# A change to a kernel

A Trainium2 kernel in raw Bass. Each change is traced through the code before it is run; then its result is given, and at the end why.

## The inputs

From the reference program:

~~~python
kernel_name = 'mk_macaron_d2_jaxref_r8_fcd4b0'
~~~

The reference program's inputs, by name, type and shape:

~~~text
L0_attn_x: float32 [16, 256, 128]
L0_attn_Wq: float32 [256, 128]
L0_attn_bq: float32 [256]
L0_attn_Wk: float32 [256, 128]
L0_attn_bk: float32 [256]
L0_attn_Wv: float32 [128, 128]
L0_attn_bv: float32 [128]
L0_attn_Wo: float32 [128, 128]
L0_attn_bo: float32 [128]
L0_attn_head_norm_w: float32 [16, 8]
L0_attn_lq1: float32 [16, 8]
L0_attn_lk1: float32 [16, 8]
L0_attn_lq2: float32 [16, 8]
L0_attn_lk2: float32 [16, 8]
L0_ffn_router_w: float32 [8, 128]
L0_ffn_experts_bias: float32 [8]
L0_ffn_w1: float32 [8, 128, 256]
L0_ffn_w3: float32 [8, 128, 256]
L0_ffn_w2: float32 [8, 256, 128]
L0_ffn_sw1: float32 [1, 128, 256]
L0_ffn_sw3: float32 [1, 128, 256]
L0_ffn_sw2: float32 [1, 256, 128]
L1_attn_q_w: float32 [128, 128]
L1_attn_k_w: float32 [128, 128]
L1_attn_v_w: float32 [128, 128]
L1_attn_o_w: float32 [128, 128]
L1_attn_cs_w1: float32 [32, 128]
L1_attn_cs_b1: float32 [32]
L1_attn_cs_w2: float32 [16, 32]
L1_attn_cs_b2: float32 [16]
L1_attn_decay_params: float32 [16, 8]
L1_ffn_ln_gamma: float32 [128]
L1_ffn_ln_beta: float32 [128]
L1_ffn_fc1_q: int32 [128, 512]
L1_ffn_fc1_scales: float32 [1, 512]
L1_ffn_fc1_bias: float32 [512]
L1_ffn_fc2_q: int32 [512, 128]
L1_ffn_fc2_scales: float32 [4, 128]
L1_ffn_fc2_bias: float32 [128]
~~~

## The kernel

This version passes the check below. Parts that the changes do not touch are left out, as marked.

~~~python
from contextlib import ExitStack
import numpy as np
import concourse.bass as bass
from concourse import mybir
F32 = mybir.dt.float32
F32R = mybir.dt.float32r
F16 = mybir.dt.float16
BF16 = mybir.dt.bfloat16
I32 = mybir.dt.int32
ALU = mybir.AluOpType
ACT = mybir.ActivationFunctionType
AX = mybir.AxisListType
P = 128
TG = 4
GN = TG * P
# ... lines 16 to 18 left out
SLOT = 256
# ... lines 20 to 28 left out
        self.engine, self.sem, self.n = engine, sem, 0
# ... lines 30 to 42 left out
    def sem(self, name):
        sem = self.nc.alloc_semaphore(f"{self.prefix}_{name}")
        self.sems.append(sem)
        return sem
# ... lines 47 to 50 left out
def wait_apart(engine, sem, value, made):
    if not isinstance(value, int):
        value = engine.compute_val(value)
        engine.wait_ge(made, 1)
    engine.wait_ge(sem, value)
class Steps:
    def __init__(self, engine, sem, per_round):
        self.engine, self.sem, self.per_round = engine, sem, per_round
    def begin(self, g):
        self.g, self.k = g, 0
    def __call__(self, instruction, apart=None):
# ... lines 62 to 70 left out
class ExpertWeights:
    def __init__(self, nc, ctx, w, tiles):
        self.w = w
        D, E = w["router_T"].shape
        NE, H = E + 1, w["w1"].shape[2]
        NC = H // P
        nm = Names(nc, ctx, "exp")
# ... lines 78 to 100 left out
        self.before = nm.sb("before", [P, P], F32)
# ... lines 102 to 118 left out
def sorted_moe(nc, tag, x, ident, neghalf, made, ew, first_layer, fetched_here, x_in=None, later=None, deq=None, ahead=0, fetch=None, begin=None):
# ... lines 120 to 164 left out
    with ExitStack() as ctx:
        nm = Names(nc, ctx, tag)
# ... lines 167 to 379 left out
        def _(a):
            def split_high(e):
                a.wait_ge(up_in[e], 32)
                nc.scalar.activation(ew.up_hi[:, e], up[:, e], ACT.Copy).then_inc(up_hi_done, 1)
            def normalise(g):
                a.wait_ge(shift_ready, g - ahead + 1)
                if g - ahead >= 2:
                    a.wait_ge(xn_lo, g - 1)
                for t in range(TG):
                    n = g * TG + t
                    last = nc.scalar.activation(xn[:, g % 2, t], x[:, n], ACT.Identity, bias=shift[:, n:n + 1], scale=rstd[:, n:n + 1])
                last.then_inc(xn_ready, 1)
            def high(g):
                a.wait_ge(xn_ready, g - ahead + 1)
                nc.scalar.activation(xh_of(g)[:, :, 0:P], xn[:, g % 2], ACT.Copy).then_inc(xn_hi, 1)
            def keep_xT(g):
                a.wait_ge(xT_in_psum, g - ahead + 1)
                nc.scalar.activation(xT[:, g].rearrange("p a n -> p (a n)"), t_ps[:, g % 2], ACT.Copy).then_inc(xT_ready, 1)
# ... lines 398 to 407 left out
            def shared_high(g):
                for c in range(NC):
# ... lines 410 to 413 left out
                    nc.scalar.activation(h_hi[:, n % HR], h[:, c], ACT.Copy).then_inc(s_hi, 1)
# ... lines 415 to 419 left out
            def item_high(i):
# ... lines 421 to 423 left out
                nc.scalar.activation(h_hi[:, i % HR], h[:, i % 2], ACT.Copy).then_inc(hi_ready, 1)
            def keep_y(s):
# ... lines 426 to 429 left out
                nc.scalar.activation(y_sb[:, s % YR].rearrange("p j d -> p (j d)"), o_ps[:, i % 2, 0:J * P], ACT.Copy).then_inc(y_ready, 1)
            order = [E] + list(range(E)) if first_layer else []
            if begin:
                a.wait_ge(made, 1)
# ... lines 434 to 471 left out
        def _(dve):
# ... lines 473 to 560 left out
            def split_down(part):
                dve.wait_ge(down_in, 32)
                step(nc.vector.tensor_copy(ew.down_hi[:, part], down[:, part]))
                nc.vector.tensor_tensor(ew.down_lo[:, part], down[:, part], ew.down_hi[:, part], ALU.subtract).then_inc(down_split, 1)
# ... lines 565 to 594 left out
            def dequantize():
                q1, q2, s1, s2, cols = later.q1, later.q2, later.s1, later.s2, later.cols
# ... lines 597 to 599 left out
                nc.vector.tensor_scalar(w1g[:], w1[:], cols[:, 0:1], None, ALU.mult).then_inc(deq_own, 1)
# ... lines 601 to 606 left out
                nc.vector.tensor_tensor(deq.bias1[:], b_ps[:, 0:deq.NC], cols[:, 2:2 + deq.NC], ALU.add).then_inc(bias1_ready, 1)
# ... lines 608 to 757 left out
        def _(pe):
# ... lines 759 to 767 left out
            def router_product(g):
# ... lines 769 to 771 left out
                for t in range(TG):
                    cols = slice(t * P, (t + 1) * P)
# ... lines 774 to 790 left out
            def shared_up(g):
                for c in range(NC):
                    n = g * NC + c
                    for which, ps, done in ((0, g_ps, s_g), (1, u_ps, s_u)):
                        if n >= 2:
                            pe.wait_ge(s_act if which == 0 else s_h, n - 1)
                        cols = slice(c * P, (c + 1) * P)
# ... lines 798 to 800 left out
            def shared_down(g):
# ... lines 802 to 804 left out
                for t in range(TG):
                    n = 0
                    cols = slice(t * P, (t + 1) * P)
# ... lines 808 to 859 left out
            def half_down(k):
# ... lines 861 to 863 left out
                for j in range(J):
                    n = 0
                    for c in range(NC):
                        cols = slice(c * SLOT + j * P, c * SLOT + (j + 1) * P)
# ... lines 868 to 872 left out
            def expert_down(s):
# ... lines 874 to 877 left out
                for j in range(J):
                    n = 0
                    for c in range(NC):
                        cols = slice(c * SLOT + j * P, c * SLOT + (j + 1) * P)
# ... lines 882 to 955 left out
        nm = Names(nc, ctx, "fetched")
# ... lines 957 to 960 left out
class DiffWeights:
    def __init__(self, nc, ctx, w):
        self.w = w
        nm = Names(nc, ctx, "later")
        D, QKV = w["wqkv"].shape
        HD = w["rope_cos"].shape[2]
# ... lines 967 to 988 left out
class LastWeights:
# ... lines 990 to 992 left out
        NF, (D, CS) = w["wv_f"].shape[0], w["cs_w1T"].shape
        nm = Names(nc, ctx, "last")
# ... lines 995 to 998 left out
        self.cols = nm.sb("cols", [P, 2 + F // P], F32)
# ... lines 1000 to 1008 left out
    def load(self, sp):
# ... lines 1010 to 1014 left out
        sp.dma_start(self.cols[:], w["ffn1_cols"]).then_inc(self.ffn_in, 16)
# ... lines 1016 to 1027 left out
        nm = Names(nc, ctx, "deq")
# ... lines 1029 to 1039 left out
        nm = Names(nc, ctx, "next")
# ... lines 1041 to 1051 left out
def quantized_ffn(nc, tag, x, ident, neghalf, made, w, out_tiles=None, stored=None, ew=None, fetch=None, following=None):
    NC = w.NC
    NG = x.shape[1] // TG - 1
    with ExitStack() as ctx:
        nm = Names(nc, ctx, tag)
# ... lines 1057 to 1139 left out
        def _(a):
            def high(g):
# ... lines 1142 to 1144 left out
                nc.scalar.activation(hT_hi[:, g % 2], t_ps[:], ACT.Copy).then_inc(hT_hi_ready, 1)
# ... lines 1146 to 1150 left out
            def keep_x(g):
                a.wait_ge(keep_ready, g + 1)
                a.wait_ge(hn_ready, g + 1)
                for t in range(TG):
                    xt = x[:, g * TG + t]
# ... lines 1156 to 1167 left out
        def _(dve):
# ... lines 1169 to 1201 left out
            def normalise(g):
                dve.wait_ge(r01_ready, g + 1)
                if g >= 1:
                    dve.wait_ge(hT_in_psum, g)
                for t in range(TG):
                    last = nc.vector.tensor_scalar(hn[:, t], x[:, g * TG + t], mv[:, g % 2, t, 0:1], r01[:, g % 2, t:t + 1],
                                                   ALU.subtract, ALU.mult)
                last.then_inc(hn_ready, 1)
# ... lines 1210 to 1224 left out
            def following_var(g):
                if following is None or not 0 <= g < following.done:
                    return
                tiles = slice(g * TG, (g + 1) * TG)
# ... lines 1229 to 1235 left out
            def following_shift(g):
                if following is None or not 0 <= g < following.done:
                    return
                tiles = slice(g * TG, (g + 1) * TG)
# ... lines 1240 to 1243 left out
            normalise(0)
# ... lines 1245 to 1252 left out
            for g in range(NG):
                if g + 1 < NG:
                    normalise(g + 1)
# ... lines 1256 to 1277 left out
        def _(pe):
# ... lines 1279 to 1285 left out
            def up(g, c):
# ... lines 1287 to 1291 left out
                for i, (wt, ht) in enumerate(parts):
                    last = nc.tensor.matmul(y_ps[:, c], wt[:, c * P:(c + 1) * P], ht[:, g % 2], start=(i == 0), stop=(i == 2))
                last.then_inc(y_in_psum, 1)
            def down(g):
# ... lines 1296 to 1301 left out
                for t in range(TG):
                    cols = slice(t * P, (t + 1) * P)
                    for c in range(NC):
                        last = nc.tensor.matmul(z_ps[:, g % 2, cols], y[:, g % 2, c, cols], w.w2[:, c],
# ... lines 1306 to 1316 left out
def diff_attention(nc, tag, x, ident, neghalf, made, later, ew, routed):
    HEADS, HD = 16, 8
    MAPS = 2 * HEADS
    CH = MAPS // 4
    S = 2 * P
# ... lines 1322 to 1327 left out
    QKV = 3 * MAPS * HD - MAPS * HD // 2
    QK = MAPS * HD
    PARTS = ((0, QK), (QK, QKV))
    LO = 32
    SCALE = HD ** -0.5
    PACK = 32
    USED = 3 * HD + 1
    LATE = P - USED + 1
# ... lines 1336 to 1341 stand in the diff
        nm = Names(nc, ctx, tag)
        qkv_bias, wo_bias, head_w, lam_in = later.qkv_bias, later.wo_bias, later.head_w, later.lam_in
        rope_cos, rope_sin = later.rope_cos, later.rope_sin
        wqkv_hi = nm.sb("wqkv_hi", [P, QKV], F16)
        wqkv_lo = nm.sb("wqkv_lo", [P, QKV], F16)
# ... lines 1347 to 1358 left out
        xT_hi = nm.sb("xT_hi", [P, S], F16)
        xT_lo = nm.sb("xT_lo", [P, S], F16)
        two_ones = nm.sb("two_ones", [P, P], F16)
        wo_rows = nm.sb("wo_rows", [P, P], F16)
        v_new = nm.sb("v_new", [P, 2, HEADS, HD], F32)
        v = nm.sb("v", [P, 2, 2, HEADS, PACK], F32)
        by_cos = nm.sb("by_cos", [P, 2, 2 * MAPS, HD], F32)
        by_sin = nm.sb("by_sin", [P, 2 * MAPS, HD], F32)
# ... lines 1367 to 1369 left out
        qT = nm.sb("qT", [P, 3, CH, S], F16)
# ... lines 1371 to 1373 left out
        kT = nm.sb("kT", [P, CH, S], F16)
        k_one = nm.sb("k_one", [P, 2, 4, CH, S], F16)
# ... lines 1376 to 1380 left out
        weighted = nm.sb("weighted", [P, 2, HEADS // 2, 2, HD], F32)
        o = nm.sb("o", [P, 2, HEADS, HD], F32)
        osq = nm.sb("osq", [P, 2, HEADS, HD], F32)
# ... lines 1384 to 1389 left out
        onT = nm.sb("onT", [P, S], F32)
# ... lines 1391 to 1393 left out
        m_ps = nm.ps("m_ps", [P, 2, 512], F32)
        m16 = [m_ps[:, i].bitcast(F16) for i in range(2)]
        if ew:
            yg = nm.sb("yg", [P, 2, 2, P], F32)
        if routed:
# ... lines 1399 to 1416 left out
            r_ps = m_ps[:, 1, 0:TG * E].rearrange("p (t e) -> p t e", e=E)
            c_ps = m_ps[:, 1, 0:(TG + 1) * E].rearrange("p (t e) -> p t e", e=E)
# ... lines 1419 to 1431 left out
        rstd_ready = nm.sem("rstd_ready")
        xn_ready = nm.sem("xn_ready")
# ... lines 1434 to 1440 stand in the diff
        pack_hi = nm.sem("pack_hi")
        pack_lo = nm.sem("pack_lo")
# ... lines 1443 to 1449 left out
        peakT_ready = nm.sem("peakT_ready")
# ... lines 1451 to 1460 left out
        o_weighted = nm.sem("o_weighted")
# ... lines 1462 to 1473 left out
        n_xn_ready = nm.sem("n_xn_ready")
# ... lines 1475 to 1510 left out
        def _(sp):
# ... lines 1512 to 1514 left out
            def rows_of(r):
                return slice(PACK * r, PACK * r + USED)
            def spread_triangles(b):
                wait_apart(sp, packT_ready, b * 4 + 4, made)
# ... lines 1519 to 1525 left out
            def peaks(b, i):
                first, n, cols = ((0, CH, slice(P, S)), (0, CH // 2, slice(0, P)), (CH // 2, CH // 2, slice(0, P)))[i]
                sp.wait_ge(peakT_ready, b * 3 + i + 1)
                if i == 1:
                    sp.wait_ge(tri_ready, (b + 1) * 128)
                for c in range(n):
                    sp.dma_start(qT[USED - 1::PACK, b % 3, first + c, cols], peakT[i][4 * c:4 * c + 4]).then_inc(peaks_in[i], 16)
# ... lines 1533 to 1541 left out
            def keys(A, B, C, D, par):
# ... lines 1543 to 1546 left out
                for half in range(2):
# ... lines 1548 to 1550 left out
                    wait_apart(sp, packT_ready, A * 4 + (4 if half else 1), made)
                    if C is not None:
                        wait_apart(sp, st_ready, C * STEPS + HALF * (half + 1), made)
                    for r in range(4):
                        rows, ch = slice(32 * r, 32 * r + 32), slice(4 * half, 4 * half + 4)
# ... lines 1556 to 1570 left out
        def _(pool):
# ... lines 1572 to 1594 left out
            def keep_v(b, par):
                new = v_new[:].rearrange("p j h d -> p (j h) d")
                to = v[:, par].rearrange("p j h w -> p (j h) w")
                nc.gpsimd.tensor_copy(to[:, :, HD + 1:2 * HD + 1], new)
                nc.gpsimd.tensor_tensor(v[:, par, :, :, 0:HD], v_new[:],
                                        branch[:].unsqueeze(1).unsqueeze(3).broadcast_to([P, 2, HEADS, HD]), ALU.mult).then_inc(v_ready, 1)
            scale_of(0)
            pool.wait_ge(packs_ready, 4)
            nc.gpsimd.memset(v[:, :, :, :, HD:HD + 1].rearrange("p a b c d -> p (a b c) d"), 1.0).then_inc(packs_ready, 1)
            nc.gpsimd.memset(k_pack[:, :, :, 3 * HD:3 * HD + 1].rearrange("p a b c -> p (a b) c"), 1.0).then_inc(packs_ready, 1)
# ... lines 1605 to 1612 left out
            def turn(A, B, C, D, par):
                norms, routes, places, sends = groups(D)
                for u in range(STEPS):
                    if C is not None:
                        key, m0, n = unit(u)
                        wait_apart(pool, exp_ready, C * STEPS + u + 1, made)
# ... lines 1619 to 1625 stand in the diff
                        scatter(sends[0], sends[1] + SEND_AT[sends[2] - sends[1]].index(u))
                    if A is not None:
                        if u in (17, 18):
                            j = u - 17
                            wait_apart(pool, pack_hi, A * 4 + 3 + j, made)
                            nc.gpsimd.tensor_tensor(q_pack[:, j, :, HD:2 * HD], rot[:, j, 0:MAPS],
# ... lines 1632 to 1639 stand in the diff
                            nc.gpsimd.tensor_tensor(rot[:, j], by_cos[:, j], by_sin[:], ALU.add).then_inc(rot_ready, 1)
                    if B is not None and u == 4:
                        if D is not None:
# ... lines 1643 to 1651 stand in the diff
                            weigh_fetched(A)
                        if u in ADD_AT:
# ... lines 1654 to 1656 left out
        def _(a):
# ... lines 1658 to 1660 left out
            nc.scalar.activation(v[:].rearrange("p a b c d -> p (a b c d)"), zeros(4 * HEADS * PACK), ACT.Copy, scale=0.0).then_inc(packs_ready, 1)
            def normalise(g, tiles):
                if tiles[0] == 0:
                    a.wait_ge(n_shift_ready, g + 1)
                    if g >= 1:
                        a.wait_ge(n_lo, g)
                for t in tiles:
                    last = nc.scalar.activation(n_xn[:, t], x[:, g * TG + t], ACT.Identity, bias=n_shift[:, t:t + 1], scale=n_rstd[:, t:t + 1])
                last.then_inc(n_xn_ready, 1)
# ... lines 1670 to 1674 left out
            def keep_peaks(b, i):
# ... lines 1676 to 1679 left out
                nc.scalar.activation(peakT[i], m16[1][0:n, 0:P], ACT.Copy).then_inc(peakT_ready, 1)
            def turn(A, B, C, D, par):
                norms, routes, places, sends = groups(D)
                for u in range(STEPS):
                    if B is not None and u == 17:
                        keep_peaks(B, 0)
                    if D is not None and u == 3:
                        a.wait_ge(pv_done, (D + 1) * PAIRS)
                        a.wait_ge(o_in_psum, D * 2 + 1)
                        nc.scalar.activation(oT[:, 0], ot_ps[:, 0], ACT.Copy).then_inc(oT_copied, 1)
                    if C is not None:
# ... lines 1691 to 1696 left out
                        if u == 14:
                            a.wait_ge(pv_done, C * PAIRS + PAIRS // 2)
                            if not below(C, 1):
# ... lines 1700 to 1708 stand in the diff
                            nc.scalar.activation(ew.xh[:, norms % 2, :, 0:P], n_xn[:], ACT.Copy).then_inc(n_hi, 1)
                    g = routes if u == 3 and places is None else norms if u == 21 and norms == routed - 1 else None
                    if g is not None:
                        a.wait_ge(n_xT_in_psum, g + 1)
                        nc.scalar.activation(ew.xT[:, g].rearrange("p a n -> p (a n)"), m16[1], ACT.Copy).then_inc(n_xT_ready, 1)
                    if D is not None:
                        if u == 8:
                            guess_rms(D)
                        if u == 13:
                            a.wait_ge(onT_in_psum, D + 1)
                            nc.scalar.activation(onT[:], m_ps[:, 0, 0:S], ACT.Copy).then_inc(onT_ready, 1)
                    if A is not None:
                        if u == 2:
                            a.wait_ge(xT_in_psum, A + 1)
                            nc.scalar.activation(xT_hi[:], m_ps[:, 0, 0:S], ACT.Copy, bias=1.0).then_inc(xT_hi_ready, 1)
                        if u == 4 and below(A, 2):
                            nc.scalar.activation(k_one[:, par].rearrange("p r c s -> p (r c s)").bitcast(F32), zeros(2 * CH * S),
                                                 ACT.Copy, scale=0.0).then_inc(packs_ready, 1)
# ... lines 1727 to 1745 stand in the diff
                                    a.wait_ge(packs_ready, 6)
                                else:
                                    a.wait_ge(packT_in_psum, A * 4)
                            src = rot[:, j, MAPS:].unsqueeze(2).broadcast_to([P, MAPS, 2, HD])
                            dst = k_pack[:, j, :, 0:2 * HD].rearrange("p m (r d) -> p m r d", d=HD)
                            nc.scalar.activation(dst, src, ACT.Copy).then_inc(pack_hi, 1)
                        if u == 15:
# ... lines 1753 to 1757 left out
                            nc.scalar.activation(kT[:, 0:4], m16[0].rearrange("p (c q) -> p c q", q=S),
                                                 ACT.Copy).then_inc(packT_ready, 1)
                        if u in (20, 21):
                            j = u - 20
                            a.wait_ge(packT_in_psum, A * 4 + 2 + j)
                            nc.scalar.activation(qT[:, A % 3, :, j * P:(j + 1) * P], m16[1 - j].rearrange("p (c q) -> p c q", q=P),
                                                 ACT.Copy).then_inc(packT_ready, 1)
                    if B is not None and u == 22:
                        keep_peaks(B, 1)
                    if A is not None and u == 23:
                        a.wait_ge(packT_in_psum, A * 4 + 4)
                        nc.scalar.activation(kT[:, 4:8], m16[0].rearrange("p (c q) -> p c q", q=S),
                                             ACT.Copy).then_inc(packT_ready, 1)
            turns(a, turn)
        @block.vector
        def _(dve):
# ... lines 1774 to 1777 left out
            def statistics(b):
# ... lines 1779 to 1781 left out
                a_step(last, made)
# ... lines 1783 to 1791 left out
            def fold_bias():
                folded = prob[:, 0:2].rearrange("p a b -> p (a b)")[:, 0:QKV]
                dve.wait_ge(means_in_psum, 1)
                for n, (lo, hi) in enumerate(PARTS):
                    last = nc.vector.scalar_tensor_tensor(folded[:, lo:hi], qkv_bias[:, lo:hi], 1.0 / P, ot_ps[:, n, 0:hi - lo],
# ... lines 1797 to 1799 left out
                once(nc.vector.tensor_copy(wqkv_hi[:], folded))
                nc.vector.tensor_tensor(wqkv_lo[:], folded, wqkv_hi[:], ALU.subtract).then_inc(prepared, 1)
# ... lines 1802 to 1830 left out
            def weigh(b, half):
# ... lines 1832 to 1834 left out
                d_step(nc.vector.reciprocal(inv[:], m_ps[:].rearrange("p j (m w) -> p j m w", w=PACK)[:, :, :, HD]))
                cols = m_ps[:].rearrange("p j (h w) -> p (j h) w", w=2 * PACK)[:, :, HD + 1:2 * PACK - HD - 1]
                om = cols.rearrange("p a (r c) -> p a r c", r=2)[:, :, :, 0:HD]
                nc.vector.tensor_tensor(weighted[:].rearrange("p j h r d -> p (j h) r d"), om,
                                        inv[:].rearrange("p j (h r) -> p (j h) r", r=2).unsqueeze(3).broadcast_to([P, HEADS, 2, HD]),
                                        ALU.mult).then_inc(o_weighted, 1)
            def combine(b, half):
                dve.wait_ge(o_weighted, b * 2 + half + 1)
                heads = slice(8 * half, 8 * half + 8)
# ... lines 1844 to 1848 left out
                nc.vector.tensor_scalar(ms[:, :, heads], ms[:, :, heads], 1.0 / HD, RMS_EPS, ALU.mult, ALU.add).then_inc(ms_ready, 1)
            def rotate(A, j):
                hf = HD // 2
                if not below(A, 1):
# ... lines 1853 to 1865 stand in the diff
                last.then_inc(rope_taken, 1)
            own = Counted(dve, n_own)
            flat = "p t e -> p (t e)"
            def norm_part(g, u):
# ... lines 1870 to 1874 left out
                if u == 2:
                    own.settle()
                    for t in range(TG):
                        last = nc.vector.bn_aggr(n_mv[:, t], n_stats[:, t])
# ... lines 1879 to 1885 stand in the diff
                    dve.wait_ge(n_hi, g + 1)
                    nc.vector.tensor_copy(n_words[:, g % 2, :, 1], ew.pair_row[:, g * TG:(g + 1) * TG])
# ... lines 1888 to 1977 left out
            def turn(A, B, C, D, par):
                norms, routes, places, sends = groups(D)
                for u in range(STEPS):
# ... lines 1981 to 1986 left out
                    if norms is not None:
                        norm_part(norms, u)
# ... lines 1989 to 1994 left out
                    if u == 14 and C is not None:
                        dve.wait_ge(pv_done, C * PAIRS + PAIRS // 2)
                        if not below(C, 1):
# ... lines 1998 to 2004 stand in the diff
                                                    ALU.mult).then_inc(on_ready, 1)
                    if ew and A is not None:
                        if u == 20 and 1 <= A < NB - 1:
                            dve.wait_ge(fetch_added, A * 2)
                    if A is not None:
# ... lines 2010 to 2019 left out
                        if u == 3:
                            dve.wait_ge(xT_hi_ready, A + 1)
                            nc.vector.scalar_tensor_tensor(xT_lo[:], m_ps[:, 0, 0:S], 1.0, xT_hi[:],
                                                           ALU.add, ALU.subtract).then_inc(xT_ready, 1)
                            if below(A, 1):
# ... lines 2025 to 2034 stand in the diff
                    if D is not None:
                        if u == 6:
# ... lines 2037 to 2039 left out
                        if u == 16:
                            dve.wait_ge(y_in_psum, D + 1)
                            xs = x[:, bass.ds(D * 2, 2)]
                            nc.vector.tensor_tensor(xs, xs, m_ps[:, 1, 0:S].rearrange("p (j d) -> p j d", d=P),
# ... lines 2044 to 2051 left out
        def _(pe):
            def scores(B, u, par):
# ... lines 2054 to 2070 left out
                for i in range(n):
                    c, r = divmod(m0 + i, 4)
                    if j:
                        last = nc.tensor.matmul(out[:, i * wd:(i + 1) * wd], qT[:, B % 3, c, P:S],
# ... lines 2075 to 2099 left out
            def values(b, pair, par):
# ... lines 2101 to 2109 left out
                for part in ((1,) if key else (1, 0)):
                    for w in (u, u + 1):
                        _, m0, n = unit(w)
                        pr = prob[:, w % RING].rearrange("p (m q) -> p m q", m=n)
                        for i in range(n):
                            c, r = divmod((m0 + i) % 16, 4)
                            col = (c % 2) * S + part * P
                            src = pr[:, i, 0:P] if key else pr[:, i, part * P:(part + 1) * P]
                            last = nc.tensor.matmul(ot_ps[32 * r:32 * r + 32, c // 2, col:col + P],
                                                    v[:, par, key, (m0 + i) // 2], src,
                                                    start=bool(key) and c % 2 == 0, stop=not key, skip_group_check=True)
                last.then_inc(pv_done, 1)
# ... lines 2122 to 2128 stand in the diff
                pe.wait_ge(n_lo, g + 1)
                for part in range(2):
                    for t in range(TG):
                        c0 = part * GN + t * P
                        last = nc.tensor.transpose(m16[1][:, c0:c0 + P], ew.xh[:, g % 2, t, part * P:(part + 1) * P], ident_h[:])
                last.then_inc(n_xT_in_psum, 1)
            def router_product(g):
                pe.wait_ge(n_xT_ready, g + 1)
                for t in range(TG):
                    cols = slice(t * P, (t + 1) * P)
                    for i, (part, w) in enumerate(((0, ew.router_hi), (0, ew.router_lo), (1, ew.router_hi))):
                        last = nc.tensor.matmul(r_ps[:, t], ew.xT[:, g, part, cols], w[:], start=(i == 0), stop=(i == 2))
# ... lines 2141 to 2146 left out
                    last = nc.tensor.matmul(c_ps[:, d:].rearrange(flat), ew.ones[:], either[:, 0:TG + 1 - d].rearrange(flat),
                                            start=False, stop=(d == TG), skip_group_check=True)
                last.then_inc(ranks_in_psum, 1)
# ... lines 2150 to 2155 stand in the diff
                    if A is not None and B is None and u in FILL:
                        keep_busy(FILL[u])
                    if B is not None:
# ... lines 2159 to 2167 left out
                    if u == 0 and C is not None:
                        pe.wait_ge(max_ready, (C + 1) * STEPS)
                        pe.wait_ge(peakT_ready, C * 3 + 2)
                        nc.tensor.transpose(m16[1][0:MAPS // 2, 0:P], peak[:, MAPS + MAPS // 2:], ident_h[:]).then_inc(peakT_in_psum, 1)
                    if u == 1 and A is not None:
# ... lines 2173 to 2175 left out
                        for j in range(2):
                            last = nc.tensor.transpose(m_ps[:, 0, j * P:(j + 1) * P], xn[:, j], ident[:])
                        last.then_inc(xT_in_psum, 1)
                    if u == 2 and routes is not None and places is None:
                        pe.wait_ge(peakT_ready, C * 3 + 3)
                        transpose_x(routes)
                    if u == 2 and places is not None and routes is None:
                        pe.wait_ge(peakT_ready, C * 3 + 3)
                        ranks(places)
                    if norms is not None and norms == routed - 1:
                        if u == 20:
                            pe.wait_ge(o_weighted, C * 2 + 1)
                            transpose_x(norms)
                        if u == 22:
                            router_product(norms)
                    if u == 17 and B is not None:
                        if D is not None:
# ... lines 2193 to 2199 stand in the diff
                        b, half = (D, 1) if u == 5 else (C, 0)
                        pe.wait_ge(oT_copied, (b * 2 + half + 1) * 2)
                        if u == 5:
                            if A is not None:
                                pe.wait_ge(xT_ready, A + 1)
                            if C is not None:
                                pe.wait_ge(peakT_ready, C * 3 + 3)
# ... lines 2207 to 2212 left out
                            pe.wait_ge(o_weighted, D * 2 + 1)
                        else:
                            if D is not None:
                                pe.wait_ge(onT_ready, D + 1)
# ... lines 2217 to 2223 stand in the diff
                            if j and u == 17 and B is not None:
                                pe.wait_ge(peakT_ready, B * 3 + 1)
                            for c in range(4):
# ... lines 2227 to 2254 stand in the diff
                    if routes is not None and u == 13:
                        bank_free(A, D)
# ... lines 2257 to 2260 left out
                    if u == 15 and D is not None:
                        pe.wait_ge(onT_ready, D + 1)
                        if routes is not None:
                            pe.wait_ge(logits_taken, routes + 1)
# ... lines 2265 to 2280 stand in the diff
                                pe.wait_ge(onT_ready, D + 1)
                        else:
                            pe.wait_ge(packT_ready, A * 4 + 3)
                        for c in range(4):
                            for j in range(2):
                                last = nc.tensor.transpose(m16[0][:, c * S + j * P:c * S + (j + 1) * P],
                                                           k_pack[:, j, 4 * (h4 + c):4 * (h4 + c) + 4].rearrange("p m e -> p (m e)"), ident_h[:])
                        last.then_inc(packT_in_psum, 1)
                    if A is not None and u in (19, 20):
                        j = u - 19
                        pe.wait_ge(pack_lo_q, A * 2 + j + 1)
                        if B is not None:
                            pe.wait_ge(peakT_ready, B * 3 + 1)
                        if C is not None:
                            pe.wait_ge(o_weighted, C * 2 + 1)
# ... lines 2296 to 2301 left out
                    if B is not None and u == 21:
# ... lines 2303 to 2305 left out
                        elif C is not None:
                            pe.wait_ge(o_weighted, C * 2 + 1)
# ... lines 2308 to 2310 left out
            for n, (lo, hi) in enumerate(PARTS):
                last = nc.tensor.matmul(ot_ps[:, n, 0:hi - lo], o[:, 0].rearrange("p h d -> p (h d)"), later.wqkv[:, lo:hi], start=True, stop=True)
            last.then_inc(means_in_psum, 1)
            turns(pe, turn)
def linear_attention(nc, tag, x, ident, neghalf, made, later, norm):
# ... lines 2316 to 2318 left out
    S = 2 * P
# ... lines 2320 to 2324 left out
    with ExitStack() as ctx:
        nm = Names(nc, ctx, tag)
# ... lines 2327 to 2336 left out
        xT_hi = nm.sb("xT_hi", [P, 2, GN], F16)
        xT_lo = nm.sb("xT_lo", [P, 2, GN], F16)
# ... lines 2339 to 2384 left out
        def _(pool):
            def scale_of(g):
                if not norm.done <= g < NG:
                    return
                tiles = slice(g * TG, (g + 1) * TG)
# ... lines 2390 to 2411 left out
        def _(a):
            a.wait_ge(later.lin_in, later.LIN_LOADS)
            nc.scalar.activation(tbase[:], rows[:, 1:2], ACT.Tanh, scale=0.5).then_inc(base_ready, 1)
            def normalise(g, b):
                a.wait_ge(norm.shift_ready, g + 1)
                if not early(g, 1):
                    a.wait_ge(xT_in_psum, g)
                for t in range(TG):
                    last = nc.scalar.activation(xn[:, t], x[:, g * TG + t], ACT.Identity,
                                                bias=norm.shift[:, g * TG + t:g * TG + t + 1], scale=norm.rstd[:, g * TG + t:g * TG + t + 1])
                last.then_inc(xn_ready, 1)
            def high(g, b):
                a.wait_ge(xT_in_psum, g + 1)
                nc.scalar.activation(xT_hi[:, b], tkq_ps[:], ACT.Copy).then_inc(xT_hi_ready, 1)
# ... lines 2426 to 2428 left out
            def decay(g, b):
# ... lines 2430 to 2434 left out
                inside = lam_ps[:, b].rearrange("p (s t) -> p s t", t=S)[:, :, 1:]
                nc.scalar.activation(inside, th[:].rearrange("p (s t) -> p s t", t=S)[:, :, 1:], ACT.Identity,
                                     bias=lam_shift[:, 0:1], scale=lam_scale[:, 0:1]).then_inc(lam_raw, 1)
            def copy_kq(g, b, which):
                a.wait_ge(kq_in_psum, g * 2 + which + 1)
                nc.scalar.activation((kT, qT)[which][:, b], tkq_ps[:], ACT.Copy).then_inc(kq_ready, 1)
            def copy_v(g, f):
# ... lines 2442 to 2444 left out
                nc.scalar.activation(v_sb[:, (f // 2) % 2], v_ps[:, 1], ACT.Copy).then_inc(v_copied, 1)
# ... lines 2446 to 2471 left out
        def _(dve):
# ... lines 2473 to 2494 left out
            def low(g, b):
                dve.wait_ge(xT_hi_ready, g + 1)
                nc.vector.tensor_tensor(xT_lo[:, b], tkq_ps[:], xT_hi[:, b], ALU.subtract).then_inc(xT_ready, 1)
# ... lines 2498 to 2561 left out
        def _(pe):
# ... lines 2563 to 2578 left out
            def project(g, b, which):
                if which == 1:
                    pe.wait_ge(kq_ready, g * 2 + 1)
                three(tkq_ps[:], w_hi[:, which], w_lo[:, which], b).then_inc(kq_in_psum, 1)
# ... lines 2583 to 2622 left out
class Begin:
    def __init__(self, x, x_tiles, x_in, ident, ident_in, neghalf, made, experts):
        self.x, self.x_tiles, self.x_in = x, x_tiles, x_in
        self.ident, self.ident_in, self.neghalf, self.made = ident, ident_in, neghalf, made
# ... lines 2627 to 2635 left out
    def clear(self, dve):
        T = self.x_tiles.shape[1]
        dve.memset(self.neghalf[:], -0.5)
        dve.memset(self.x[:, T:], 0.0).then_inc(self.made, 1)
def build(nc, phases, x_d, const, ins, out_d):
    T = x_d.shape[0] * x_d.shape[1] // P
    NG = T // TG
    with ExitStack() as ctx:
        nm = Names(nc, ctx, "all")
# ... lines 2645 to 2648 left out
        made = nm.sem("made")
# ... lines 2650 to 2655 left out
        if "a" not in phases:
            with nc.Block() as block:
# ... lines 2658 to 2665 left out
                def _(dve):
                    begin.clear(dve)
                    dve.wait_ge(made, 1)
# ... lines 2669 to 2674 left out
        last = LastWeights(nc, ctx, ins)
# ... lines 2676 to 2765 left out
~~~

## The check

Each version is built for the chip and then run in the instruction-level simulator with its race detector on. The run must end, and the outputs must be finite and agree with the reference within bounds. A version can fail by a data race, a semaphore race, a deadlock, NaN or inf, wrong values, a read of memory that it has not written, or a refusal by the build. The simulator fills memory that was never written with NaN and refuses most reads of bytes that still belong to an earlier tile. The race detector takes semaphore waits and drains, with what follows from them, as order. Queue order serves between TensorE's matmuls and transposes, except in the row-tile case below; on another engine it does not order a compute instruction's write after an earlier compute instruction's read, whatever the distance. It also counts as data races, when nothing orders them, two engines on one PSUM bank and 32-partition quadrant, reads included; two matmuls from different row tiles of one tiling mode into one bank and quadrant; and two Pool instructions in which different Q7 cores both read or both write the same 16 partitions, the cores being counted from each operand's start partition. A wait on an engine's compute instruction covers its earlier compute instructions. Most reads of SBUF or PSUM bytes last written under another tensor's name are refused, padding included.

## Change 1, to the kernel above

~~~diff
--- before.py
+++ after.py
@@ -1336,6 +1336,7 @@
     RMS_EPS = 1e-6
     FILL = {1: 5, 3: 5, 8: 8, 12: 8, 14: 9, 17: 4}
     WEIGH_AT = 1
+    NORMALISE_AT = {8: (0,), 9: (1, 2), 11: (3,)}
     ADD_AT = (3, 6)
     SEND_AT = {4: (16, 18, 20, 22), 8: (10, 13, 16, 18, 19, 20, 22, 23)}
     with ExitStack() as ctx:
@@ -1434,7 +1435,8 @@
         xT_in_psum = nm.sem("xT_in_psum")
         xT_hi_ready = nm.sem("xT_hi_ready")
         xT_ready = nm.sem("xT_ready")
-        qkv_in_psum = nm.sem("qkv_in_psum")
+        qk_in_psum = nm.sem("qk_in_psum")
+        v_in_psum = nm.sem("v_in_psum")
         rope_taken = nm.sem("rope_taken")
         v_taken = nm.sem("v_taken")
         rot_ready = nm.sem("rot_ready")
@@ -1619,7 +1621,7 @@
                         pr = prob[:, u % RING].rearrange("p (m q) -> p m q", m=n)[:, :, 0:P]
                         nc.gpsimd.affine_select(out=pr, in_=pr, compare_op=ALU.is_ge, fill=0.0, base=0,
                                                 pattern=[[0, n], [1, P]], channel_multiplier=-1).then_inc(prob_ready, 1)
-                    if norms is not None and u == 6:
+                    if norms is not None and u == 5:
                         pool.wait_ge(n_var_ready, norms + 1)
                         nc.gpsimd.tensor_tensor(n_rstd[:], n_var[:], neghalf[:, 0:TG], ALU.pow).then_inc(n_rstd_ready, 1)
                     if sends and u in SEND_AT[sends[2] - sends[1]]:
@@ -1632,8 +1634,8 @@
                                                     q_pack[:, j, :, 0:HD], ALU.subtract).then_inc(pack_lo_q, 1)
                         if u == 21:
                             scale_of(A + 1)
-                        if u in (9, 12):
-                            j = (u - 9) // 3
+                        if u in (8, 10):
+                            j = (u - 8) // 2
                             pool.wait_ge(rope_taken, A * 2 + j + 1)
                             if not below(A, 1):
                                 pool.wait_ge(pack_lo, A * 2)
@@ -1643,9 +1645,9 @@
                             wait_apart(pool, pv_done, (D + 1) * PAIRS, made)
                         if below(B, 1):
                             pool.wait_ge(prepared, 3)
-                        wait_apart(pool, v_taken, B * 2 + 2, made)
+                        wait_apart(pool, v_taken, B + 1, made)
                         keep_v(B, 1 - par)
-                    if D is not None and u == 8:
+                    if D is not None and u == 9:
                         rms_of(D)
                     if ew and A is not None and 1 <= A < NB - 1:
                         if u == WEIGH_AT:
@@ -1700,9 +1702,9 @@
                                 a.wait_ge(o_in_psum, C * 2)
                             nc.scalar.activation(oT[:, 0], ot_ps[:, 0], ACT.Copy).then_inc(oT_copied, 1)
                     if norms is not None:
-                        if u in (10, 11):
-                            normalise(norms, (0, 1) if u == 10 else (2, 3))
-                        if u == 16:
+                        if u in NORMALISE_AT:
+                            normalise(norms, NORMALISE_AT[u])
+                        if u == 13:
                             a.wait_ge(n_xn_ready, 2 * norms + 2)
                             if norms >= 2:
                                 a.wait_ge(scattered[norms % 2], norms // 2 * 2 * TG * 16)
@@ -1727,19 +1729,18 @@
                         if u == 5 and below(A, 1):
                             a.wait_ge(lam_summed, 1)
                             nc.scalar.activation(lam_exp[:], lam_sum[:], ACT.Exp).then_inc(lam_exped, 1)
-                        if u in (9, 12):
-                            j = (u - 9) // 3
-                            a.wait_ge(rope_taken, A * 2 + j + 1)
+                        if u == 12:
+                            a.wait_ge(v_in_psum, A + 1)
                             if B is not None:
                                 a.wait_ge(v_ready, B + 1)
-                            nc.scalar.activation(v_new[:, j].rearrange("p h d -> p (h d)"), m_ps[:, 1, QK:QKV - QK], ACT.Copy).then_inc(v_taken, 1)
+                            nc.scalar.activation(v_new[:].rearrange("p j h d -> p (j h d)"), m_ps[:, 0, 0:S], ACT.Copy).then_inc(v_taken, 1)
                         if u in (16, 17):
                             j = u - 16
                             src = rot[:, j, 0:MAPS].unsqueeze(2).broadcast_to([P, MAPS, 2, HD])
                             dst = q_pack[:, j].rearrange("p m (r d) -> p m r d", d=2 * HD)[:, :, :, 0:HD]
                             nc.scalar.activation(dst, src, ACT.Copy).then_inc(pack_hi, 1)
-                        if u in (12, 13):
-                            j = u - 12
+                        if u in (10, 12):
+                            j = (u - 10) // 2
                             a.wait_ge(rot_ready, A * 2 + j + 1)
                             if j == 0:
                                 if below(A, 1):
@@ -1853,13 +1854,13 @@
                     dve.wait_ge(pack_hi, A * 4)
                     dve.wait_ge(pack_lo, A * 2)
                     dve.wait_ge(pack_lo_q, A * 2)
-                dve.wait_ge(qkv_in_psum, A * 2 + j + 1)
-                qk = m_ps[:, :, 0:QK].rearrange("p b (m d) -> p b m d", d=HD)
-                if j:
-                    dve.wait_ge(rot_ready, A * 2 + 1)
+                dve.wait_ge(qk_in_psum, A + 1)
+                qk = m_ps[:, :, j * QK:(j + 1) * QK].rearrange("p b (m d) -> p b m d", d=HD)
                 cos = by_cos[:, j].rearrange("p (b m) d -> p b m d", b=2)
                 sin = by_sin[:].rearrange("p (b m) d -> p b m d", b=2)
                 nc.vector.tensor_tensor(cos, qk, rope_cos[:, j].unsqueeze(1).unsqueeze(1).broadcast_to([P, 2, MAPS, HD]), ALU.mult)
+                if j:
+                    dve.wait_ge(rot_ready, A * 2 + 1)
                 for lo, hi in ((0, hf), (hf, 0)):
                     last = nc.vector.tensor_tensor(sin[:, :, :, lo:lo + hf], qk[:, :, :, hi:hi + hf],
                                                    rope_sin[:, j, lo:lo + hf].unsqueeze(1).unsqueeze(1).broadcast_to([P, 2, MAPS, hf]), ALU.mult)
@@ -1879,7 +1880,7 @@
                     own.mark(last)
                     own.settle()
                     nc.vector.tensor_scalar(n_var[:], n_mv[:, :, 1], LN_EPS, None, ALU.add).then_inc(n_var_ready, 1)
-                if u == 9:
+                if u == 7:
                     dve.wait_ge(n_rstd_ready, g + 1)
                     nc.vector.scalar_tensor_tensor(n_shift[:], n_mv[:, :, 0], -1.0, n_rstd[:], ALU.mult, ALU.mult).then_inc(n_shift_ready, 1)
                 if u == 17:
@@ -1998,7 +1999,7 @@
                             dve.wait_ge(o_in_psum, C * 2)
                         nc.vector.tensor_copy(oT[:, 1], ot_ps[:, 1]).then_inc(oT_copied, 1)
                     if D is not None:
-                        if u == 10:
+                        if u == 11:
                             dve.wait_ge(rms_ready, D + 1)
                             nc.vector.tensor_tensor(on[:].rearrange("p j h d -> p (j h) d"), o[:].rearrange("p j h d -> p (j h) d"),
                                                     rms[:].rearrange("p j h -> p (j h)").unsqueeze(2).broadcast_to([P, 2 * HEADS, HD]),
@@ -2025,10 +2026,10 @@
                                 prepare_packs()
                         if u == 16 and below(A, 1):
                             prepare_branch()
-                        if u in (8, 11):
-                            rotate(A, (u - 8) // 3)
-                        if u in (13, 14):
-                            j = u - 13
+                        if u in (7, 9):
+                            rotate(A, (u - 7) // 2)
+                        if u in (12, 13):
+                            j = u - 12
                             dve.wait_ge(pack_hi, A * 4 + 1 + j)
                             nc.vector.tensor_tensor(k_pack[:, j, :, 2 * HD:3 * HD], rot[:, j, MAPS:],
                                                     k_pack[:, j, :, 0:HD], ALU.subtract).then_inc(pack_lo, 1)
@@ -2122,7 +2123,7 @@
             def bank_free(A, D):
                 if A is not None:
                     pe.wait_ge(rope_taken, A * 2 + 2)
-                    pe.wait_ge(v_taken, A * 2 + 2)
+                    pe.wait_ge(v_taken, A + 1)
                 else:
                     pe.wait_ge(o_weighted, D * 2 + 2)
             def transpose_x(g):
@@ -2150,6 +2151,10 @@
             def keep_busy(n):
                 for i in range(n if ew else 0):
                     nc.tensor.matmul(st_ps[:, i % 2], ew.ident_h[:], ew.up_hi[:, 0].rearrange("p a h -> p (a h)"), start=True, stop=True)
+            def project(out, j, cols):
+                for i, (xt, wt) in enumerate(((xT_hi, wqkv_hi), (xT_hi, wqkv_lo), (xT_lo, wqkv_hi))):
+                    last = nc.tensor.matmul(out, xt[:, j * P:(j + 1) * P], wt[:, cols], start=(i == 0), stop=(i == 2))
+                return last
             def turn(A, B, C, D, par):
                 norms, routes, places, sends = groups(D)
                 for u in range(STEPS):
@@ -2193,7 +2198,7 @@
                             pe.wait_ge(x_added, D + 1)
                         elif A is not None:
                             pe.wait_ge(rope_taken, A * 2 + 2)
-                            pe.wait_ge(v_taken, A * 2 + 2)
+                            pe.wait_ge(v_taken, A + 1)
                         pe.wait_ge(max_ready, B * STEPS + 16)
                         nc.tensor.transpose(m16[1][0:MAPS, 0:P], peak[:, 0:MAPS], ident_h[:]).then_inc(peakT_in_psum, 1)
                     if (u == 5 and D is not None) or (u == 17 and C is not None):
@@ -2217,7 +2222,7 @@
                                 pe.wait_ge(x_added, D + 1)
                             elif A is not None:
                                 pe.wait_ge(rope_taken, A * 2 + 2)
-                                pe.wait_ge(v_taken, A * 2 + 2)
+                                pe.wait_ge(v_taken, A + 1)
                             if A is not None:
                                 pe.wait_ge(packT_ready, A * 4 + 1)
                         for j in range(2):
@@ -2227,28 +2232,27 @@
                                 last = nc.tensor.transpose(m_ps[:, j, c * P:(c + 1) * P],
                                                            oT[:, c // 2, (c % 2) * S + j * P:(c % 2) * S + (j + 1) * P], ident[:])
                         last.then_inc(o_in_psum, 1)
-                    if u in (7, 10) and A is not None:
-                        j = (u - 7) // 3
+                    if u == 7 and A is not None:
                         pe.wait_ge(xT_ready, A + 1)
                         if below(A, 1):
                             pe.wait_ge(prepared, 1)
-                        if j == 1:
-                            pe.wait_ge(rope_taken, A * 2 + 1)
-                            pe.wait_ge(v_taken, A * 2 + 1)
-                        else:
-                            if C is not None:
-                                pe.wait_ge(peakT_ready, C * 3 + 3)
-                            if D is not None:
-                                pe.wait_ge(o_weighted, D * 2 + 2)
-                        for part, (lo, hi) in enumerate(PARTS):
-                            out = m_ps[:, part, 0:hi - lo]
-                            for i, (xt, wt) in enumerate(((xT_hi, wqkv_hi), (xT_hi, wqkv_lo), (xT_lo, wqkv_hi))):
-                                last = nc.tensor.matmul(out, xt[:, j * P:(j + 1) * P], wt[:, lo:hi], start=(i == 0), stop=(i == 2))
-                        last.then_inc(qkv_in_psum, 1)
+                        if C is not None:
+                            pe.wait_ge(peakT_ready, C * 3 + 3)
+                        if D is not None:
+                            pe.wait_ge(o_weighted, D * 2 + 2)
+                        for j in range(2):
+                            for part in range(2):
+                                last = project(m_ps[:, part, j * QK:(j + 1) * QK], j, slice(part * QK, (part + 1) * QK))
+                        last.then_inc(qk_in_psum, 1)
+                    if u == 11 and A is not None:
+                        pe.wait_ge(rope_taken, A * 2 + 2)
+                        for j in range(2):
+                            last = project(m_ps[:, 0, j * P:(j + 1) * P], j, slice(2 * QK, QKV))
+                        last.then_inc(v_in_psum, 1)
                     if u == 13 and D is not None:
                         pe.wait_ge(on_ready, D + 1)
                         if A is not None:
-                            pe.wait_ge(rope_taken, A * 2 + 2)
+                            pe.wait_ge(v_taken, A + 1)
                         for j in range(2):
                             last = nc.tensor.transpose(m_ps[:, 0, j * P:(j + 1) * P], on[:, j].rearrange("p h d -> p (h d)"), ident[:])
                         last.then_inc(onT_in_psum, 1)
@@ -2265,16 +2269,17 @@
                             if places is not None:
                                 pe.wait_ge(ranks_taken, routes + 1)
                         if A is not None:
-                            pe.wait_ge(v_taken, A * 2 + 2)
+                            pe.wait_ge(rope_taken, A * 2 + 2)
                         for j in range(2):
                             out = m_ps[:, 1, j * P:(j + 1) * P]
                             nc.tensor.matmul(out, two_ones[:], wo_rows[:], start=True, stop=False)
                             last = nc.tensor.matmul(out, onT[:, j * P:(j + 1) * P], wo[:], start=False, stop=True)
                         last.then_inc(y_in_psum, 1)
-                    if A is not None and u in (15, 22):
-                        h4 = 0 if u == 15 else 4
-                        if u == 15:
+                    if A is not None and u in (14, 22):
+                        h4 = 0 if u == 14 else 4
+                        if u == 14:
                             pe.wait_ge(pack_lo, A * 2 + 2)
+                            pe.wait_ge(v_taken, A + 1)
                             if below(A, 1):
                                 pe.wait_ge(prepared, 2)
                             if D is not None:
~~~

### Trace

1. Hunks in order.
- `NORMALISE_AT = {8: (0,), 9: (1, 2), 11: (3,)}` is added.
- `qkv_in_psum` becomes `qk_in_psum` and `v_in_psum`.
- Pool: `n_rstd` moves from u 6 to 5, the rope adds from 9/12 to 8/10, `rms_of` from 8 to 9. `keep_v` waits `v_taken` at B + 1.
- ACT: `normalise` goes from two calls to three. The high copy into `ew.xh` moves from u 16 to 13. The v copy becomes one instruction from bank 0 at u 12, and the k_pack copies move to 10/12.
- DVE: `rotate` reads both halves j of both `m_ps` banks at u 7/9, and its `rot_ready` wait goes after the cos product. `n_shift` moves to u 7, `on` to 11, pack_lo to 12/13.
- PE: `bank_free` and the other `v_taken` waits are recounted. q/k are projected at u 7, v at u 11. The onT wait becomes `v_taken`, the y wait becomes `rope_taken`, and the k transposes move from u 15 to 14.

2. Geometry. QK = 256 and QKV = 640. At u 7, bank `part` receives columns j*256..j*256+256 from weight columns part*256..: 512 fp32, exactly one 2 KiB bank. The four groups run one after another, so the `start` of j = 1 clears bits under j = 0 only once that group is complete. The data stays. `rotate` views columns j*QK..(j+1)*QK with b = part, which matches q in bank 0 and k in bank 1.

3. v. Weight columns `slice(2 * QK, QKV)` = 512:640 go to bank 0 columns j*128. ACT copies `m_ps[:, 0, 0:S]`, 256 values, into `v_new` as (j h d), 2*16*8 = 256. The shapes and order agree. `v_taken` rises by one per turn: A = 0 gives 1, A = 1 gives 2. Every printed wait is A + 1 or B + 1, so the counts agree.

4. Is bank 0 free when v is written? `pe.wait_ge(rope_taken, A * 2 + 2)` comes after both rotates, which are the readers of both banks. Next in bank 0 are onT at u 13, which waits `v_taken`, and the k transposes at u 14, which wait `v_taken` and, with D, `onT_ready`. Bank 1 takes y at u 15 after `rope_taken`, and router logits after `bank_free`. All are closed by those waits.

5. Is by_cos[:, 1] overwritten too early, now that the `rot_ready` wait is later? A reader of it is the Pool add of the previous turn. `dve.wait_ge(pack_hi, A * 4)` covers ACT's k copies, which waited for `rot_ready` at (A-1)*2+2. That read is ordered. by_sin, the single buffer, is still written after `dve.wait_ge(rot_ready, A * 2 + 1)`.

6. Is there a cycle? DVE rotate 0 (u 7) feeds the Pool add (u 8), then DVE rotate 1 (u 9), Pool add (u 10), PE v (u 11) and ACT copy (u 12). ACT's k copy at u 10 needs the Pool add of u 8, and the one at u 12 needs the add of u 10. For the norm chain, n_var is DVE u 2, rstd Pool u 5, shift DVE u 7, normalise ACT u 8. Each step points to an earlier u, and no printed wait turns back.

7. `v_new` reuse: ACT at u 12 waits `v_ready` B + 1, and `keep_v` for B ran at u 4. Its increment is on the second Pool instruction and covers the copy before it.

8. Count of `n_xn_ready`. `normalise` ends with `last.then_inc(n_xn_ready, 1)`, once per call. Before, there were two calls per group, so `a.wait_ge(n_xn_ready, 2 * norms + 2)` was the exact total. Now u 8, 9 and 11 make three calls:
- norms = 0: the increments reach 1, 2, 3, and the wait asks for 2. It passes after tiles 1 and 2, with tile 3 still open.
- norms = 1: the count starts at 3 and reaches 4, 5, 6. The wait asks for 4, met by tile 0 alone.
- norms = 2: the count starts at 6 and the wait asks for 6. It is met before the group begins.
The consumer is `activation(ew.xh[:, norms % 2, :, 0:P], n_xn[:], ACT.Copy)`, which reads all four tiles.

9. Does being on one engine save it? Write and read are both on ACT, the write at u 11 and the read at u 13. The Trainium skill's VectorE page says a same-engine read-after-write is not safe without a semaphore, and it measured a stale ScalarE accumulator output used as the next operand. The detector takes waits and drains as order, and grants queue order only to TensorE.

10. Does another wait cover tile 3? It would have to follow from an ACT instruction issued after tile 3, that is, from u 12 on. At u 12 ACT waits `v_in_psum`, whose PE work waits for `rope_taken`, from rotates at u 7 and 9. It also waits `rot_ready` A*2+2, whose Pool add at u 10 has waited for exp counts only through u 10. Neither follows tile 3. `n_shift_ready` and `n_lo` precede it. The `scattered` wait concerns older groups. The exp waits at u 12 and 13 (lines 1691 to 1696) are left out. Only a scores matmul for u 13 that waited for the exp of u 12 would give cover, and that is not printed. The onT wait at u 13 stands after the high copy in the code.

11. Other readers of `n_xn`: the low part on DVE waits `n_hi`, which follows the high copy, so it adds no earlier fault. The `xh` slot reuse keeps its `scattered` wait, though the copy is three steps earlier.

12. Ranking. The PSUM regrouping, the v path and the recounted semaphores hold. The fault is the unchanged `2 * norms + 2` against three increments per group. Already in group 0 it leaves the tile 3 write of `n_xn` unordered with the copy that reads it. The values may come out right in issue order, so the forecast is a data race report on `n_xn`, unless an unprinted exp wait happens to order it.

Verdict before the run: it fails with a data race (chance of passing: 10 in 100).

### Result

The version failed with a data race.

~~~text
RaceCondition: Single-core race (core 0)
READ(diff_n_xn) without proper synchronization with prior op WRITE(diff_n_xn) which is Activation instruction #378, but this READ is only synchronized with Activation instructions through #377.
Prior Instruction I-9522 : ACT Activation out=[dt.float32@diff_n_xn_set+384:[[512, 128], [1, 128]]] in=[dt.float32@all_x_set+384:[[4608, 128], [1, 128]], dt.float32@diff_n_shift_set+3:[[4, 128], [1, 1]], dt.float32@diff_n_rstd_set+3:[[4, 128], [1, 1]], 0] func=ActivationFunctionType.Identity  update:S[diff_n_xn_ready]++1
Current Instruction I-9535 : ACT Activation wait:S[diff_n_xn_ready]>=2 out=[dt.float16@exp_xh_set:[[2080, 128], [260, 4], [1, 128]]] in=[dt.float32@diff_n_xn_set:[[512, 128], [1, 512]], 0, 1, 0] func=ActivationFunctionType.Copy  update:S[diff_n_hi]++1
~~~

## Trying a fix

Step 8 found this fault. Prior instruction I-9522 is tile 3, at `diff_n_xn_set+384`. Current instruction I-9535 is the high copy of all 512 columns, held only by `diff_n_xn_ready` >= 2. The message's #378 is tile 3, and #377 is where cover ends.

~~~diff
--- before.py
+++ after.py
@@ -1706,5 +1706,5 @@
                             normalise(norms, NORMALISE_AT[u])
                         if u == 13:
-                            a.wait_ge(n_xn_ready, 2 * norms + 2)
+                            a.wait_ge(n_xn_ready, len(NORMALISE_AT) * (norms + 1))
                             if norms >= 2:
                                 a.wait_ge(scattered[norms % 2], norms // 2 * 2 * TG * 16)
~~~

Three calls of `normalise` per group give totals 3, 6 and 9, and the wait now asks for exactly these, so the high copy is ordered after tile 3. All three calls stand before u 13 on ACT, so the wait adds no cycle. The risk is a second fault hidden so far, in the regrouped `m_ps` banks or the earlier `ew.xh` write, where some waits are unprinted. The printed waits there hold, so a pass is likelier. Chance of passing: 80 in 100.

The patched version passed the check.

The run confirms that the exact total, 3 per group, removes the report and that the check finds nothing else; the patched version was not run on a chip. The patch cures the fault: the high copy now waits for tile 3 itself. It gives up only a copy that starts before `n_xn` is complete, and keeps the three-call split. Another place to mend, not run, is `normalise`, with an increment only for the group's last tiles and a wait for `norms + 1`.

## Why change 1 failed

The rule comes from the check: outside TensorE, queue order does not stand for completion, so a read on ScalarE needs a wait or a drain that covers the last write. Before the change, two calls a group made the old total, 2 * (norms + 1), exact, and that wait protected the copy.

Harm on a chip is unclear and not run. The Trainium skill's VectorE page says a same-engine read-after-write needs a semaphore and measured stale reads between consecutive instructions, but says one intervening DVE op removed them. Here, where `A is not None`, ACT runs the v and k copies at u 12 between write and read, so whether the copy would read stale data is not settled.

The trace in hindsight. The trace's forecast was right. Step 8 decided it, and its counts for groups 1 and 2 also recount correctly. Step 10 left one doubt, whether an unprinted exp wait covers tile 3; the message settles it for group 0 with "only synchronized with Activation instructions through". In step 11 the DVE wait `dve.wait_ge(n_hi, g + 1)` is printed, but the low part that follows it is not. The PSUM, v and rotate doubts closed in steps 2 to 7 drew no report in the patched version, whose difference is this one wait.

To carry over. When a change splits a producer that increments a semaphore once per call into more calls, recount every wait on that semaphore per group; outside TensorE, issue order to the reader does not replace the missing count under this check.
